# A change to a kernel

A Trainium2 kernel in Tile for eight cores. Each change is traced through the code before it is run; then its result is given, and at the end why.

## The inputs

From the reference program:

~~~python
kernel_name = 'mk_flamingo_gated_d1_seqx_r4_ea8c8d'
~~~

The reference program's inputs, by name, type and shape, before any split over the cores:

~~~text
x: bfloat16 [8, 256, 1024]
ctx_4096: bfloat16 [8, 256, 1024]
g_xattn: bfloat16 [1]
g_ffn: bfloat16 [1]
L0_ffn_rmsnorm_weight: bfloat16 [1024]
L0_ffn_Wg: bfloat16 [2752, 1024]
L0_ffn_Wu: bfloat16 [2752, 1024]
L0_ffn_Wd: bfloat16 [1024, 2752]
~~~

## The kernel

This version passes the check below.

~~~python
from contextlib import ExitStack
import itertools
import numpy as np
import concourse.bass as bass
from concourse import mybir
from concourse.libnrt import PhysicalAddress
from concourse.replica_groups import get_dma_mask_from_physical, logical_to_physical_core_id
BF = mybir.dt.bfloat16
F32 = mybir.dt.float32
F16 = mybir.dt.float16
ALU = mybir.AluOpType
ACTF = mybir.ActivationFunctionType
AX = mybir.AxisListType
ENG = mybir.EngineType
CORES = ("core_a", "core_b", "hbm")
GROUPS = [list(range(8))]
L, D, I = 256, 1024, 2752
RI = I // 8
LO = RI - 256
NB = 22
M16 = 1536.0
M32 = 12582912.0
def input_shard_spec():
    return {
        "x": (CORES, None, None),
        "ctx_4096": (CORES, None, None),
        "L0_ffn_Wg": (CORES, None),
        "L0_ffn_Wu": (CORES, None),
        "L0_ffn_Wd": (CORES, None),
    }
def _tables():
    t = np.arange(L)[:, None].astype(np.float64)
    k = np.arange(128)[None, :].astype(np.float64)
    fer = np.cos(2 * np.pi * k * t / 256) / 16
    fer[:, 0] = ((-1.0) ** np.arange(L)) / 16
    fei = -np.sin(2 * np.pi * k * t / 256) / 16
    fei[:, 0] = 0
    w = 2 * np.pi * (2 * k + 1) / 512
    for_ = np.cos(w * t) / 16
    foi = -np.sin(w * t) / 16
    forj, foij = for_.copy(), foi.copy()
    forj[255] -= for_.sum(0)
    foij[255] -= foi.sum(0)
    p = np.arange(L)[None, :].astype(np.float64)
    kk = np.arange(128)[:, None].astype(np.float64)
    ger = np.cos(2 * np.pi * kk * p / 256)
    ger[0] = 0.5 * ((-1.0) ** np.arange(L))
    gei = -np.sin(2 * np.pi * kk * p / 256)
    gei[0] = 0
    wo = 2 * np.pi * (2 * kk + 1) / 512
    gor = np.cos(wo * p)
    goi = -np.sin(wo * p)
    lin = np.full((L,), 1.0 / 512)
    lin[255] += 0.5
    two = lambda ms: [h for m in ms for h in (m[:128], m[128:])]
    fwd = np.concatenate(two((fer, fei, forj, foij, for_, foi)), axis=1)
    inv = np.concatenate([ger, gei, -gei, gor, goi, lin.reshape(2, 128).T], axis=1)
    return fwd.astype(np.float16), inv.astype(np.float16)
def kernel(tc, ins, outs):
    nc = tc.nc
    V, S, T, G = nc.vector, nc.scalar, nc.tensor, nc.gpsimd
    x, ctx = ins["x"], ins["ctx_4096"]
    wgd, wud, wdd = ins["L0_ffn_Wg"], ins["L0_ffn_Wu"], ins["L0_ffn_Wd"]
    out = outs[0]
    fwd_np, inv_np = _tables()
    fwd_d = nc.inline_tensor(fwd_np, name="dft_fwd")
    inv_d = nc.inline_tensor(inv_np, name="dft_inv")
    id16_d = nc.inline_tensor(np.eye(128, dtype=np.float16), name="id16")
    NR = (128, 128, LO)
    ws_d = [nc.dram_tensor(f"ws_d{k}", [2, 8 * NR[k]], F32) for k in range(3)]
    wsd_d = nc.dram_tensor("wsd_d", [D, 1], F32)
    with ExitStack() as es:
        consts = es.enter_context(tc.sbuf_pool(name="consts", bufs=1))
        ps = es.enter_context(tc.psum_pool(name="ps", bufs=1))
        def bank(tag, shape=(128, 512), dt=F32):
            return ps.tile(list(shape), dt, name=tag, bufs=2)
        ID = consts.tile([128, 128], F16, name="id16")
        wrm = consts.tile([128, D], BF, name="wrm")
        gv = consts.tile([128, 2], BF, name="gv")
        x1 = consts.tile([128, 2, D], F32, name="x1")
        qT = [[consts.tile([128, 4, 128], BF, name=f"qT{t}{h}") for h in range(2)] for t in range(2)]
        ln = consts.tile([128, 2, D], F16, name="ln")
        th = consts.tile([128, 2], F32, name="th")
        halfm = consts.tile([128, 2], F32, name="halfm")
        wsc = consts.tile([128, 8], F32, name="wsc")
        amx = consts.tile([128, 8], F32, name="amx")
        sq = consts.tile([128, 2], F32, name="sq")
        wsb = [consts.tile([128, 2, 1024], F32, name="wsb0"), None, None]
        snd = [consts.tile([128, 2, 8, NR[k]], BF, name=f"snd{k}") for k in range(3)]
        raws = [consts.tile([128, 2, D], BF, name=f"raw{k}", tag=f"raw{min(k, 1)}") for k in (0, 2)]
        raws = [raws[0], None, raws[1]]
        wtsA = es.enter_context(tc.sbuf_pool(name="wtsA", bufs=1, side="right"))
        wt0 = wtsA.tile([128, 8, 2, 8, 128], BF, name="wt0", tag="wt0")
        wts2 = tc.alloc_tile_pool(name="wts2", bufs=1, side="right")
        wt1 = wts2.tile([128, 8, 2, 8, 128], BF, name="wt1")
        wtl = wts2.tile([128, 16, 8 * LO], BF, name="wtl")
        wt01 = [wt0, wt1]
        attn = tc.alloc_tile_pool(name="attn", bufs=1)
        fwd = attn.tile([128, 12, 128], F16, name="fwd")
        inv_t = attn.tile([128, 5 * L + 2], F16, name="inv")
        inv = inv_t[:, 0:5 * L].rearrange("p (a b) -> p a b", a=5)
        linth = attn.tile([128, 2], F16, name="linth")
        xb = attn.tile([128, 2, D], BF, name="xb")
        cb = attn.tile([128, 2, D], BF, name="cb")
        FER, FEI, FORJ, FOIJ, FOR, FOI = [(fwd[:, 2 * i, :], fwd[:, 2 * i + 1, :]) for i in range(6)]
        GER, GEI, GEIN, GOR, GOI = range(5)
        for t in range(2):
            for h in range(2):
                (nc.sync if h == 0 else nc.scalar).dma_start(out=xb[:, t, 512 * h:512 * h + 512], in_=x[0, 128 * t:128 * t + 128, 512 * h:512 * h + 512])
        nc.sync.dma_start(out=cb[:, 0, :], in_=ctx[0, 0:128, :])
        nc.scalar.dma_start(out=fwd[:, 0:4, :], in_=fwd_d[:, 0:512].rearrange("p (a b) -> p a b", a=4))
        nc.sync.dma_start(out=cb[:, 1, :], in_=ctx[0, 128:256, :])
        nc.sync.dma_start(out=raws[0][:, 0, :], in_=wgd[0:128, :])
        nc.scalar.dma_start(out=gv[:, 0:1], in_=ins["g_xattn"][:].partition_broadcast(128))
        nc.scalar.dma_start(out=gv[:, 1:2], in_=ins["g_ffn"][:].partition_broadcast(128))
        nc.sync.dma_start(out=inv_t[:], in_=inv_d[:, :])
        nc.sync.dma_start(out=raws[0][:, 1, :], in_=wud[0:128, :])
        nc.sync.dma_start(out=ID[:], in_=id16_d[:, :])
        nc.sync.dma_start(out=fwd[:, 4:12, :], in_=fwd_d[:, 512:1536].rearrange("p (a b) -> p a b", a=8))
        nc.sync.dma_start(out=wrm[:], in_=ins["L0_ffn_rmsnorm_weight"][:].partition_broadcast(128))
        nc.sync.dma_start(out=raws[2][0:LO, 0, :], in_=wgd[256:RI, :])
        nc.sync.dma_start(out=raws[2][0:LO, 1, :], in_=wud[256:RI, :])
        G.memset(halfm[:], -0.5)
        wz = attn.tile([128, 512], BF, name="wz")
        G.memset(wz[:], 0.0)
        ms = es.enter_context(tc.manual_schedule(engines={ENG.PE, ENG.DVE, ENG.Activation, ENG.Pool}))
        wcm = tc.collective(replica_groups=GROUPS, shared_outs=[wt0[:], wt1[:], wtl[:]] + [w[:, :] for w in ws_d], sems=6, stream="w")
        cc = wcm.__enter__()
        def warm(n):
            pb = bank("pb")
            for _ in range(n):
                T.matmul(pb[:], lhsT=wz[:, 0:128], rhs=wz[:], start=True, stop=True)
        S.activation(th[:], halfm[:], ACTF.Tanh)
        warm(10)
        def absmax(k, g):
            n = NR[k]
            c = slice(2 * k + g, 2 * k + g + 1)
            V.tensor_reduce(amx[0:n, c], raws[k][0:n, g, :], AX.X, ALU.max, apply_absolute_value=True)
            V.tensor_scalar(wsc[0:n, c], amx[0:n, c], 1.0 / 127.0, 1e-8, ALU.mult, ALU.max)
            V.reciprocal(amx[0:n, c], wsc[0:n, c])
        def absmax0(g):
            c = slice(g, g + 1)
            V.tensor_reduce(amx[:, c], raws[0][:, g, :], AX.X, ALU.max, apply_absolute_value=True)
            yield
            V.tensor_scalar(wsc[:, c], amx[:, c], 1.0 / 127.0, 1e-8, ALU.mult, ALU.max)
            yield
            V.reciprocal(amx[:, c], wsc[:, c])
            yield
        def wquant(k, g, pool):
            n = NR[k]
            c = 2 * k + g
            wq = pool if isinstance(pool, bass.AP) else pool.tile([128, D], F16, name="wq", bufs=2)
            if (k, g) == (0, 0):
                G.tensor_scalar(wq[0:n, :], raws[k][0:n, g, :], amx[0:n, c:c + 1], M16, ALU.mult, ALU.add)
            else:
                S.activation(wq[0:n, :], raws[k][0:n, g, :], ACTF.Copy, bias=M16, scale=amx[0:n, c:c + 1])
            return wq
        def wtrans(k, wq):
            n = NR[k]
            pt = bank("pc", [128, 8, 128], F16)
            for d in range(8):
                T.transpose(pt[:, d, 0:n], wq[0:n, 128 * d:128 * d + 128], ID[0:n, 0:n])
            return pt
        def wevac(k, g, pt):
            S.activation(snd[k][:, g, :, :], pt[:, :, 0:NR[k]], ACTF.Copy, bias=-M16)
        def wsend_s(k):
            n = NR[k]
            for g in range(2):
                cc.remote_dma_broadcast_einops(ws_d[k][g:g + 1, :].rearrange("o (r n) -> (r n) o", n=n), wsc[0:n, 2 * k + g:2 * k + g + 1],
                                               remote_sem=cc.sems[3 + k], repeat="R c g -> S (R c) g")
            cc.wait_inc(cc.sems[3 + k], 32, acquire=[ws_d[k][:, :]])
            nc.sync.dma_start(out=wsb[k][:].rearrange("p g i -> p (g i)"),
                              in_=ws_d[k][:, :].rearrange("g i -> (g i)").partition_broadcast(128))
        def wsend(k):
            if k < 2:
                cc.remote_dma_broadcast_einops(wt01[k][:].rearrange("p r a b c -> p r (a b c)"), snd[k][:].rearrange("p a b c -> p (a b c)"),
                                               remote_sem=cc.sems[k], repeat="R p f -> S p R f")
            else:
                for g in range(2):
                    cc.remote_dma_broadcast_einops(wtl[:, 8 * g:8 * g + 8, :], snd[2][:, g, :, :],
                                                   remote_sem=cc.sems[2], repeat="R p b c -> S p b (R c)")
            cc.wait_inc(cc.sems[k], 16 if k < 2 else 32, acquire=[(wt01[k] if k < 2 else wtl)[:]])
        rot = itertools.cycle(("pa", "pd"))
        def dftmm(mat, src, cs):
            w = cs.stop - cs.start
            pb = bank(next(rot))
            for t in range(2):
                T.matmul(pb[:, 0:w], lhsT=mat[t], rhs=src[:, t, cs], start=(t == 0), stop=(t == 1))
            return pb[:, 0:w]
        ke = attn.tile([128, 2, D], F16, name="ke")
        uo = attn.tile([128, 2, D], F16, name="uo")
        qe = attn.tile([128, 2, D], F16, name="qe")
        xn = attn.tile([128, 2, D], F16, name="xn")
        aT = xn
        st1 = consts.tile([128, 2, 2, 6], F32, name="st1")
        mv1 = consts.tile([128, 2, 2], F32, name="mv1")
        rs1 = consts.tile([128, 2], F32, name="rs1")
        H2 = [slice(0, 512), slice(512, 1024)]
        CH = [slice(0, 512), slice(512, 1024)]
        def ln1(t):
            V.bn_aggr(mv1[:, t, :], st1[:, t, :, :].rearrange("p a b -> p (a b)"))
            yield
            V.tensor_scalar(rs1[:, t:t + 1], mv1[:, t, 1:2], 1e-5, None, ALU.add)
            G.tensor_tensor(rs1[:, t:t + 1], rs1[:, t:t + 1], halfm[:, 0:1], ALU.pow)
            yield
        def ln1s(t, h):
            V.bn_stats(st1[:, t, h, :], xb[:, t, 512 * h:512 * h + 512])
        l0, l1 = ln1(0), ln1(1)
        ln1s(0, 0)
        ln1s(0, 1)
        next(l0)
        ln1s(1, 0)
        next(l0)
        ln1s(1, 1)
        next(l1)
        next(l1)
        def kdft(c):
            for m, mat in enumerate((FER, FEI)):
                S.copy(ke[:, m, H2[c]], dftmm(mat, cb, H2[c]))
        pc4 = [attn.tile([128, 4, 512], F16, name=f"pc4{c}") for c in range(2)]
        def qdft(c):
            for m, mat in enumerate((FER, FEI)):
                S.copy(qe[:, m, H2[c]], dftmm(mat, xn, H2[c]))
        def outer(eng, out_, ab, bb, cols, m=slice(0, 2)):
            w = cols.stop - cols.start
            nm_ = m.stop - m.start
            eng.tensor_tensor(out_[:, 2 * m.start:2 * m.stop, cols].rearrange("p (m n) c -> p m n c", n=2),
                              ab[:, m, cols].unsqueeze(2).broadcast_to([128, nm_, 2, w]),
                              bb[:, :, cols].unsqueeze(1).broadcast_to([128, nm_, 2, w]), ALU.mult)
        def qprod(eng, c, cols):
            outer(eng, pc4[c], qe[:, :, H2[c]], ke[:, :, H2[c]], cols)
        def corr(jp):
            cp = bank("pb", [128, 2, L])
            for jj in range(2):
                j = 2 * jp + jj
                c, o = j // 4, 128 * (j % 4)
                for i, gi in enumerate((GER, GEIN, GEI, GER)):
                    T.matmul(cp[:, jj, :], lhsT=pc4[c][:, i, o:o + 128], rhs=inv[:, gi, :], start=(i == 0), stop=(i == 3))
            return cp
        tks = {}
        def tkA(j, co):
            m8 = attn.tile([128, 2, 16], F32, name="m8", bufs=2)
            for jj in range(2):
                V.max(m8[:, jj, 0:8], co[:, jj, :])
                yield
            tks[j] = [co, m8]
        def tkB(j):
            co, m8 = tks[j]
            nb = attn.tile([128, 2], F32, name="nb", bufs=2)
            e = attn.tile([128, 2, L], F16, name="e", bufs=2)
            mr = attn.tile([128, 2, L], F32, name="mr", bufs=2)
            V.tensor_scalar(nb[:], m8[:, :, 0], -2.0, None, ALU.mult)
            for jj in range(2):
                V.match_replace(mr[:, jj, :], m8[:, jj, 0:8], co[:, jj, :], -3.0e38)
            for jj in range(2):
                S.activation(e[:, jj, :], co[:, jj, :], ACTF.Exp, bias=nb[:, jj:jj + 1], scale=2.0)
            for jj in range(2):
                V.max(m8[:, jj, 8:16], mr[:, jj, :])
            tks[j].append(e)
        def tkC(j, eng):
            co, m8, e = tks[j]
            sm_ = attn.tile([128, 2], F32, name="sms", bufs=2)
            rc = attn.tile([128, 2], F32, name="rc", bufs=2)
            a = attn.tile([128, 2, L], F16, name="a", bufs=2)
            dg = attn.tile([128, 2, 128], F16, name="dg", bufs=2)
            for jj in range(2):
                V.scalar_tensor_tensor(a[:, jj, :], co[:, jj, :], m8[:, jj, 10:11], e[:, jj, :], ALU.is_ge, ALU.mult, accum_out=sm_[:, jj:jj + 1])
            V.reciprocal(rc[:], sm_[:])
            for jj in range(2):
                if eng is G:
                    G.tensor_scalar(dg[:, jj, :], IDT[:], rc[:, jj:jj + 1], 1.0, ALU.mult, ALU.mult)
                else:
                    eng.tensor_scalar(dg[:, jj, :], IDT[:], rc[:, jj:jj + 1], None, ALU.mult)
            tks[j] = (a, dg)
        def atr(j):
            a, dg = tks[j]
            pt = bank("pa", [128, 2, 2, 128])
            for jj in range(2):
                for h in range(2):
                    T.matmul(pt[:, h, jj, :], lhsT=a[:, jj, 128 * h:128 * h + 128], rhs=dg[:, jj, :], start=True, stop=True)
            S.copy(aT[:, :, 256 * j:256 * j + 256], pt[:].rearrange("p h j c -> p h (j c)"))
        def udft(c):
            for m, mat in enumerate((FORJ, FOIJ)):
                S.copy(uo[:, m, H2[c]], dftmm(mat, cb, H2[c]))
        AE = [attn.tile([128, 4, 512], F16, name="ae0")[:], qe[:].rearrange("p a (b c) -> p (a b) c", b=2)]
        PP = [attn.tile([128, 8, 512], F16, name=f"pp{c}")[:] for c in range(2)]
        def adft(j, h):
            c, cs = j // 2, slice(256 * (j % 2), 256 * (j % 2) + 256)
            pt = bank("pa", [128, 2, 256])
            for m in range(2):
                for t in range(2):
                    T.matmul(pt[:, m, :], lhsT=((FER, FEI), (FOR, FOI))[h][m][t], rhs=aT[:, t, 256 * j:256 * j + 256], start=(t == 0), stop=(t == 1))
            S.copy(AE[c][:, 2 * h:2 * h + 2, cs], pt[:])
        def aprod(eng, j, lo, hi):
            c = j // 2
            cols = slice(256 * (j % 2) + lo, 256 * (j % 2) + hi)
            ae, pp = AE[c], PP[c]
            outer(eng, pp[:, 0:4, :], ke[:, :, CH[c]], ae[:, 0:2, :], cols)
            outer(eng, pp[:, 4:8, :], uo[:, :, CH[c]], ae[:, 2:4, :], cols)
            eng.tensor_tensor(pp[:, 2::4, cols], pp[:, 2::4, cols], pp[:, 1::4, cols], ALU.subtract)
            eng.tensor_tensor(pp[:, 0::4, cols], pp[:, 0::4, cols], pp[:, 3::4, cols], ALU.add)
        st2 = consts.tile([128, 2, 2, 6], F32, name="st2")
        mv2 = consts.tile([128, 2, 2], F32, name="mv2")
        rr = consts.tile([128, 2], F32, name="rr")
        rr8 = consts.tile([128, 2], F32, name="rr8")
        nm = consts.tile([128, 2], F32, name="nm")
        mt = consts.tile([128, 2], F32, name="mt")
        dmy = consts.tile([128, 2], F32, name="dmy")
        iq = consts.tile([128, 2], F32, name="iq")
        pos = {}
        def oinit(c, tag):
            pos[c] = [bank(tag), bank(tag)]
            for t in range(2):
                T.matmul(pos[c][t][:], lhsT=ID[:], rhs=xb[:, t, CH[c]], start=True, stop=False)
                for i in range(2):
                    T.matmul(pos[c][t][:], lhsT=linth[:, i:i + 1].broadcast_to([128, 128]), rhs=cb[:, i, CH[c]], start=False, stop=False)
        def oinv(j):
            c, cs = j // 2, slice(256 * (j % 2), 256 * (j % 2) + 256)
            for t in range(2):
                for i, (gi, pi) in enumerate(((GEI, 2), (GOI, 6), (GER, 0), (GOR, 4))):
                    T.matmul(pos[c][t][:, cs], lhsT=inv[:, gi, 128 * t:128 * t + 128], rhs=PP[c][:, pi, cs], start=False, stop=(i == 3 and j % 2 == 1))
        def x1stats(t, q):
            V.bn_stats(st2[:, t, q, :], pos[q][t][:])
        def xnorm(t):
            V.tensor_scalar(xn[:, t, :], xb[:, t, :], mv1[:, t, 0:1], rs1[:, t:t + 1], ALU.subtract, ALU.mult)
        kdft(0)
        xnorm(0)
        xnorm(1)
        qdft(0)
        wq0 = []
        for _ in absmax0(0):
            pass
        wq0.append(wquant(0, 0, attn))
        su_ = absmax0(1)
        qprod(V, 0, slice(0, 256))
        qprod(V, 0, slice(256, 512))
        next(su_)
        kdft(1)
        qdft(1)
        rot = itertools.repeat("pa")
        co0 = corr(0)
        S.activation(th[:], gv[:], ACTF.Tanh)
        G.tensor_scalar(linth[:], inv_t[:, 5 * L:5 * L + 2], th[:, 0:1], 1.0, ALU.mult, ALU.mult)
        IDT = attn.tile([128, 128], F16, name="idt")
        G.tensor_scalar(IDT[:], ID[:], th[:, 0:1], 1.0, ALU.mult, ALU.mult)
        ta = tkA(0, co0)
        next(ta)
        next(su_)
        next(ta)
        next(su_)
        for _ in ta:
            pass
        wq0.append(wquant(0, 1, attn))
        wsend_s(0)
        qprod(G, 1, slice(192, 512))
        co1 = corr(1)
        tkB(0)
        pts = [wtrans(0, wq0[0])]
        udft(0)
        pts.append(wtrans(0, wq0[1]))
        wevac(0, 0, pts[0])
        wevac(0, 1, pts[1])
        for _ in tkA(1, co1):
            pass
        tkC(0, G)
        qprod(V, 1, slice(0, 192))
        wsend(0)
        oinit(0, "pd")
        co2 = corr(2)
        tkB(1)
        atr(0)
        for _ in tkA(2, co2):
            pass
        tkC(1, G)
        udft(1)
        adft(0, 0)
        co3 = corr(3)
        adft(0, 1)
        tkB(2)
        aprod(G, 0, 0, 256)
        atr(1)
        for _ in tkA(3, co3):
            pass
        tkC(2, G)
        adft(1, 0)
        adft(1, 1)
        tkB(3)
        oinit(1, "pc")
        tkC(3, V)
        atr(2)
        adft(2, 0)
        adft(2, 1)
        atr(3)
        aprod(V, 1, 0, 256)
        oinv(0)
        adft(3, 0)
        adft(3, 1)
        aprod(G, 2, 192, 256)
        aprod(V, 2, 0, 192)
        oinv(1)
        S.activation(dmy[:], th[:], ACTF.Silu)
        for t in range(2):
            S.copy(x1[:, t, CH[0]], pos[0][t][:])
        aprod(G, 3, 208, 256)
        aprod(V, 3, 0, 208)
        oinv(2)
        oinv(3)
        warm(14)
        pos2 = pos[1]
        def lnq(t):
            c = slice(t, t + 1)
            V.tensor_reduce(mt[:, c], ln[:, t, :], AX.X, ALU.max, apply_absolute_value=True)
            V.reciprocal(iq[:, c], mt[:, c])
            V.tensor_scalar(iq[:, c], iq[:, c], 127.0, rr8[:, c], ALU.mult, ALU.min)
            V.tensor_scalar(ln[:, t, :], ln[:, t, :], iq[:, c], M16, ALU.mult, ALU.add)
        def qtrans(t):
            pt = [bank("pb" if t else "pc", [128, 8, 128], F16) for h in range(2)]
            for d in range(8):
                T.transpose(pt[d // 4][:, d % 4, :], ln[:, t, 128 * d:128 * d + 128], ID[:])
            for h in range(2):
                S.activation(qT[t][h][:], pt[h][:, 0:4, :], ACTF.Copy, bias=-M16)
        def agg(t):
            c = slice(t, t + 1)
            V.bn_aggr(mv2[:, t, :], st2[:, t, :, :].rearrange("p a b -> p (a b)"))
            V.tensor_scalar(nm[:, c], mv2[:, t, 0:1], -1.0, None, ALU.mult)
            V.tensor_scalar(rr[:, c], mv2[:, t, 1:2], 1.0 + 1e-6, 1e-11, ALU.mult, ALU.add)
            G.tensor_tensor(rr[:, c], rr[:, c], halfm[:, 0:1], ALU.pow)
            G.tensor_scalar(rr8[:, c], rr[:, c], 1e8, 1.0, ALU.mult, ALU.mult)
        for t in range(2):
            x1stats(t, 0)
        x1stats(0, 1)
        agg(0)
        S.copy(x1[:, 0, 512:1024], pos2[0][:])
        S.activation(ln[:, 0, 0:512], x1[:, 0, 0:512], ACTF.Identity, bias=nm[:, 0:1])
        S.copy(x1[:, 1, 512:1024], pos2[1][:])
        V.scalar_tensor_tensor(ln[:, 0, 512:1024], x1[:, 0, 512:1024], mv2[:, 0, 0:1], wrm[:, 512:1024], ALU.subtract, ALU.mult)
        V.tensor_tensor(ln[:, 0, 0:512], ln[:, 0, 0:512], wrm[:, 0:512], ALU.mult)
        lnq(0)
        x1stats(1, 1)
        agg(1)
        qtrans(0)
        S.activation(ln[:, 1, :], x1[:, 1, :], ACTF.Identity, bias=nm[:, 1:2])
        attn.release()
        ffn = es.enter_context(tc.sbuf_pool(name="ffn", bufs=1, reuse_waits="tile"))
        wsb[2] = ffn.tile([128, 2, 8 * LO], F32, name="wsbl")
        wsb[1] = ffn.tile([128, 2, 1024], F32, name="wsb1")
        hb = ffn.tile([128, 2, I], F16, name="hb")
        q2T = ffn.tile([128, 2, NB, 128], BF, name="q2T")
        rawd = ffn.tile([128, I], BF, name="rawd")
        wdq = ffn.tile([128, I], F16, name="wdq")
        sndd = ffn.tile([128, NB, 128], BF, name="sndd")
        wdtB = ffn.tile([128, 8, 6, 128], BF, name="wdtB")
        mxp = ffn.tile([128, 2, 6], F32, name="mxp")
        m2 = ffn.tile([128, 2], F32, name="m2")
        s2 = ffn.tile([128, 2], F32, name="s2")
        i2 = ffn.tile([128, 2], F32, name="i2")
        dax = ffn.tile([128, 4], F32, name="dax")
        raws[1] = consts.tile([128, 2, D], BF, name="raw1b", tag="raw0")
        nc.sync.dma_start(out=raws[1][:, 0, :], in_=wgd[128:256, :])
        nc.sync.dma_start(out=raws[1][:, 1, :], in_=wud[128:256, :])
        nc.sync.dma_start(out=rawd[:], in_=wdd[:, :])
        G.memset(sndd[64:128, NB - 1, :], 0.0)
        def gmm(k, t, o, w, g):
            pb = bank("pd" if g else "pa")
            for d in range(8):
                if k < 2:
                    T.matmul(pb[:, 0:w].rearrange("p (r c) -> p r c", c=128), lhsT=qT[t][d // 4][:, d % 4, :],
                             rhs=wt01[k][:, o // 128:(o + w) // 128, g, d, :], start=(d == 0), stop=(d == 7))
                else:
                    T.matmul(pb[:, 0:w], lhsT=qT[t][d // 4][:, d % 4, :], rhs=wtl[:, 8 * g + d, o:o + w], start=(d == 0), stop=(d == 7))
            return pb
        BASE = (0, 1024, 2048)
        CI = {(0, 0): 0, (0, 512): 1, (1, 0): 2, (1, 512): 3, (2, 0): 4, (2, 352): 5}
        def gact(k, t, o, w, pg):
            gs = ffn.tile([128, 512], F32, name="gs", bufs=2)
            sg = ffn.tile([128, 512], F32, name="sg", bufs=2)
            V.scalar_tensor_tensor(gs[:, 0:w], pg[:, 0:w], sq[:, t:t + 1], wsb[k][:, 0, o:o + w], ALU.mult, ALU.mult)
            S.activation(sg[:, 0:w], gs[:, 0:w], ACTF.Silu)
            G.tensor_tensor(sg[:, 0:w], sg[:, 0:w], wsb[k][:, 1, o:o + w], ALU.mult)
            return sg
        def uact(k, t, o, w, pu, sg):
            hs = hb[:, t, BASE[k] + o:BASE[k] + o + w]
            V.scalar_tensor_tensor(hs, pu[:, 0:w], sq[:, t:t + 1], sg[:, 0:w], ALU.mult, ALU.mult)
            V.tensor_reduce(mxp[:, t, CI[(k, o)]:CI[(k, o)] + 1], hs, AX.X, ALU.max, apply_absolute_value=True)
        dsrc = rawd[:].rearrange("p (r c) -> p r c", r=8)
        def wd_absmax(k):
            V.tensor_reduce(dax[:, k:k + 1], rawd[:, (0, 1024, 2048)[k]:(1024, 2048, I)[k]], AX.X, ALU.max, apply_absolute_value=True)
        def wd_scale():
            V.tensor_reduce(amx[:, 6:7], dax[:, 0:3], AX.X, ALU.max)
            V.tensor_scalar(wsc[:, 6:7], amx[:, 6:7], 1.0 / 127.0, 1e-8, ALU.mult, ALU.max)
            V.reciprocal(amx[:, 6:7], wsc[:, 6:7])
        def wd_quant(k):
            n = NR[k]
            V.tensor_scalar(wdq[:, 1024 * k:1024 * k + 8 * n].rearrange("p (r c) -> p r c", r=8),
                            dsrc[:, :, 128 * k:128 * k + n], amx[:, 6:7], M16, ALU.mult, ALU.add)
        def tr22(src, j0, dst):
            nj = min(8, NB - j0)
            pt = bank("pb" if j0 == 8 else "pc", [128, 8, 128], F16)
            for j in range(nj):
                n = 128 if j0 + j < 21 else 64
                T.transpose(pt[0:n, j, :], src[:, 128 * (j0 + j):128 * (j0 + j) + n], ID[:])
            if j0 + nj == NB:
                S.activation(dst[:, j0:NB - 1, :], pt[:, 0:nj - 1, :], ACTF.Copy, bias=-M16)
                S.activation(dst[0:64, NB - 1, :], pt[0:64, nj - 1, :], ACTF.Copy, bias=-M16)
            else:
                S.activation(dst[:, j0:j0 + nj, :], pt[:, 0:nj, :], ACTF.Copy, bias=-M16)
        def q2quant(t):
            c = slice(t, t + 1)
            V.tensor_reduce(m2[:, c], mxp[:, t, :], AX.X, ALU.max)
            V.tensor_scalar(s2[:, c], m2[:, c], 1.0 / 127.0, 1e-8, ALU.mult, ALU.max)
            V.reciprocal(i2[:, c], s2[:, c])
            for a, b in ((0, 1024), (1024, 2048), (2048, I)):
                V.tensor_scalar(hb[:, t, a:b], hb[:, t, a:b], i2[:, c], M16, ALU.mult, ALU.add)
        def q2trans(t):
            for j0 in (0, 8, 16):
                tr22(hb[:, t, :], j0, q2T[:, t, :, :])
        st = {}
        def sqs():
            V.tensor_tensor(sq[:], mt[:], rr[:], ALU.mult)
            V.tensor_scalar(sq[:], sq[:], 1.0 / 127.0, 1e-8, ALU.mult, ALU.max)
        def after(n):
            if n == 0:
                st["wq2"] = []
                for g in range(2):
                    absmax(2, g)
                    st["wq2"].append(wquant(2, g, ffn))
                wsend_s(2)
                V.tensor_tensor(ln[:, 1, :], ln[:, 1, :], wrm[:], ALU.mult)
                lnq(1)
                sqs()
                pts = [wtrans(2, st["wq2"][g]) for g in range(2)]
                for g in range(2):
                    wevac(2, g, pts[g])
                wsend(2)
                qtrans(1)
                st["wq1"] = []
                for g in range(2):
                    absmax(1, g)
                    st["wq1"].append(wquant(1, g, wdq[:, 1024 * g:1024 * g + 1024]))
                wsend_s(1)
            if n == 2:
                pts = [wtrans(1, st["wq1"][g]) for g in range(2)]
                for g in range(2):
                    wevac(1, g, pts[g])
                wsend(1)
            if n in (1, 2, 3):
                wd_absmax(n - 1)
            if n == 3:
                wd_scale()
            if n == 4:
                for k in range(3):
                    wd_quant(k)
            if n == 5:
                tr22(wdq[:], 0, sndd)
            if n == 6:
                tr22(wdq[:], 8, sndd)
            if n == 7:
                tr22(wdq[:], 16, sndd)
                wcm.__exit__(None, None, None)
                wdtA = st["wdtA"] = wtsA.tile([128, 8, 16, 128], BF, name="wdtA", tag="wt0")
                with tc.collective(replica_groups=GROUPS, shared_outs=[wdtA[:], wdtB[:], wsd_d[:, :]], sems=3, stream="w") as cd:
                    cd.remote_dma_broadcast_einops(wsd_d[:, :], wsc[:, 6:7], remote_sem=cd.sems[1], repeat="R p f -> S (R p) f")
                    cd.remote_dma_broadcast_einops(wdtA[:].rearrange("p r b c -> p r (b c)"),
                                                   sndd[:, 0:16, :].rearrange("p b c -> p (b c)"), remote_sem=cd.sems[0], repeat="R p f -> S p R f")
                    cd.remote_dma_broadcast_einops(wdtB[:].rearrange("p r b c -> p r (b c)"),
                                                   sndd[:, 16:22, :].rearrange("p b c -> p (b c)"), remote_sem=cd.sems[2], repeat="R p f -> S p R f")
                    cd.wait_inc(cd.sems[1], 16, acquire=[wsd_d[:, :]])
                    cd.wait_inc(cd.sems[0], 16, acquire=[wdtA[:]])
                    cd.wait_inc(cd.sems[2], 16, acquire=[wdtB[:]])
            if n == 9:
                q2quant(0)
            if n == 10:
                q2trans(0)
        units = [(k, t, o, w) for k, t in ((0, 0), (0, 1), (2, 0), (2, 1), (1, 0), (1, 1))
                 for o, w in (((0, 512), (512, 512)) if k < 2 else ((0, 352), (352, 352)))]
        pend = None
        for n, (k, t, o, w) in enumerate(units):
            pg = gmm(k, t, o, w, 0)
            if n == 0:
                pu = gmm(k, t, o, w, 1)
                after(0)
            sg = gact(k, t, o, w, pg)
            if pend:
                uact(*pend)
            if 0 < n < 4:
                after(n)
            if n:
                pu = gmm(k, t, o, w, 1)
            pend = (k, t, o, w, pu, sg)
            if n in (9, 11):
                uact(*pend)
                pend = None
            if n >= 4:
                after(n)
        wts2.release()
        wdtA = st["wdtA"]
        tail = es.enter_context(tc.sbuf_pool(name="tail", bufs=1, side="right"))
        wsd_bc = tail.tile([128, D], F32, name="wsd_bc")
        nc.sync.dma_start(out=wsd_bc[:], in_=wsd_d[:, :].rearrange("d o -> (d o)").partition_broadcast(128))
        q2quant(1)
        V.tensor_scalar(wsd_bc[:], wsd_bc[:], th[:, 1:2], None, ALU.mult)
        GRP = [(0, 0, 512), (0, 512, 512), (1, 0, 512), (1, 512, 256), (1, 768, 256)]
        ob = tail.tile([128, 2, D], BF, name="ob")
        gat = [tail.tile([128, 8, w], BF, name=f"gat{i}") for i, (t, o, w) in enumerate(GRP)]
        with tc.collective(replica_groups=GROUPS, shared_outs=[g[:] for g in gat], sems=len(GRP), stream="o") as co:
            for i, (t, o, w) in enumerate(GRP):
                hs = slice(o, o + w)
                po = bank("pd" if i % 2 else "pa")
                r0, r1 = o // 128, (o + w) // 128
                for j in range(NB):
                    n = 128 if j < 21 else 64
                    rhs = wdtA[0:n, r0:r1, j, :] if j < 16 else wdtB[0:n, r0:r1, j - 16, :]
                    T.matmul(po[:, 0:w].rearrange("p (r c) -> p r c", c=128), lhsT=q2T[0:n, t, j, :], rhs=rhs, start=(j == 0), stop=(j == NB - 1))
                if i == 0:
                    q2trans(1)
                y = tail.tile([128, 512], F32, name="yo", bufs=2)
                V.scalar_tensor_tensor(y[:, 0:w], po[:, 0:w], s2[:, t:t + 1], wsd_bc[:, hs], ALU.mult, ALU.mult)
                V.tensor_tensor(ob[:, t, hs], y[:, 0:w], x1[:, t, hs], ALU.add)
            for arm in tc.SwitchCoreId([ENG.Pool, ENG.SP]):
                rank = arm.logical % 8
                root = logical_to_physical_core_id(arm.logical - rank, arm.node_id_4, trn_type="TRN2")
                pa = PhysicalAddress.from_phys(root)
                if rank == 0:
                    co.wait_entry_barrier(synchronizes=[g[:] for g in gat])
                for i, (t, o, w) in enumerate(GRP):
                    if rank:
                        co.remote_dma(gat[i][:, rank, :], ob[:, t, o:o + w], remote_sem=co.sems[i], pid=pa.pnc, routing_id=pa.rid,
                                      dma_engine_mask=get_dma_mask_from_physical(arm.pa.phys, root))
                    else:
                        nc.sync.dma_start(out=out[0, 128 * t:128 * t + 128, o:o + w], in_=ob[:, t, o:o + w])
                        total = sum(bin(get_dma_mask_from_physical(logical_to_physical_core_id(arm.logical + r, arm.node_id_4, trn_type="TRN2"), root)).count("1")
                                    for r in range(1, 8))
                        co.wait_inc(co.sems[i], total, acquire=[gat[i][:]])
                        nc.sync.dma_start(out=out[1:8, 128 * t:128 * t + 128, o:o + w].rearrange("b p c -> p b c"), in_=gat[i][:, 1:8, :])
~~~

## The check

Each version is built for the chip and then run in the instruction-level simulator with its race detector on. The run must end, and the outputs must be finite and agree with the reference within bounds. A version can fail by a data race, a semaphore race, a deadlock, NaN or inf, wrong values, a read of memory that it has not written, or a refusal by the build. The simulator fills memory that was never written with NaN and refuses most reads of bytes that still belong to an earlier tile. Tile gives a tile its slot at its first write; tiles of one tag take their slots in the order in which the code first writes them, while other ready work may be reordered; a deadlock over slots is found when the kernel is built. The race detector takes semaphore waits and drains, with what follows from them, as order. Queue order serves between TensorE's matmuls and transposes, except in the row-tile case below; on another engine it does not order a compute instruction's write after an earlier compute instruction's read, whatever the distance. It also counts as data races, when nothing orders them, two engines on one PSUM bank and 32-partition quadrant, reads included; two matmuls from different row tiles of one tiling mode into one bank and quadrant; and two Pool instructions in which different Q7 cores both read or both write the same 16 partitions, the cores being counted from each operand's start partition. A wait on an engine's compute instruction covers its earlier compute instructions. Most reads of SBUF or PSUM bytes last written under another tensor's name are refused, padding included.

## Change 1, to the kernel above

~~~diff
--- before.py
+++ after.py
@@ -82,6 +82,7 @@
         ln = consts.tile([128, 2, D], F16, name="ln")
         th = consts.tile([128, 2], F32, name="th")
         halfm = consts.tile([128, 2], F32, name="halfm")
+        c127 = consts.tile([128, 1], F32, name="c127")
         wsc = consts.tile([128, 8], F32, name="wsc")
         amx = consts.tile([128, 8], F32, name="amx")
         sq = consts.tile([128, 2], F32, name="sq")
@@ -121,6 +122,7 @@
         nc.sync.dma_start(out=raws[2][0:LO, 0, :], in_=wgd[256:RI, :])
         nc.sync.dma_start(out=raws[2][0:LO, 1, :], in_=wud[256:RI, :])
         G.memset(halfm[:], -0.5)
+        G.memset(c127[:], 127.0)
         wz = attn.tile([128, 512], BF, name="wz")
         G.memset(wz[:], 0.0)
         ms = es.enter_context(tc.manual_schedule(engines={ENG.PE, ENG.DVE, ENG.Activation, ENG.Pool}))
@@ -244,7 +246,7 @@
                 V.max(m8[:, jj, 0:8], co[:, jj, :])
                 yield
             tks[j] = [co, m8]
-        def tkB(j):
+        def tkB(j, hook=None):
             co, m8 = tks[j]
             nb = attn.tile([128, 2], F32, name="nb", bufs=2)
             e = attn.tile([128, 2, L], F16, name="e", bufs=2)
@@ -252,19 +254,24 @@
             V.tensor_scalar(nb[:], m8[:, :, 0], -2.0, None, ALU.mult)
             for jj in range(2):
                 V.match_replace(mr[:, jj, :], m8[:, jj, 0:8], co[:, jj, :], -3.0e38)
+                if hook and jj == 0:
+                    hook()
             for jj in range(2):
                 S.activation(e[:, jj, :], co[:, jj, :], ACTF.Exp, bias=nb[:, jj:jj + 1], scale=2.0)
             for jj in range(2):
                 V.max(m8[:, jj, 8:16], mr[:, jj, :])
             tks[j].append(e)
-        def tkC(j, eng):
+        def tkC(j):
             co, m8, e = tks[j]
             sm_ = attn.tile([128, 2], F32, name="sms", bufs=2)
+            a = attn.tile([128, 2, L], F16, name="a", bufs=2)
+            for jj in range(2):
+                V.scalar_tensor_tensor(a[:, jj, :], co[:, jj, :], m8[:, jj, 10:11], e[:, jj, :], ALU.is_ge, ALU.mult, accum_out=sm_[:, jj:jj + 1])
+            tks[j] = (a, sm_)
+        def tkD(j, eng):
+            a, sm_ = tks[j]
             rc = attn.tile([128, 2], F32, name="rc", bufs=2)
-            a = attn.tile([128, 2, L], F16, name="a", bufs=2)
             dg = attn.tile([128, 2, 128], F16, name="dg", bufs=2)
-            for jj in range(2):
-                V.scalar_tensor_tensor(a[:, jj, :], co[:, jj, :], m8[:, jj, 10:11], e[:, jj, :], ALU.is_ge, ALU.mult, accum_out=sm_[:, jj:jj + 1])
             V.reciprocal(rc[:], sm_[:])
             for jj in range(2):
                 if eng is G:
@@ -291,12 +298,16 @@
                 for t in range(2):
                     T.matmul(pt[:, m, :], lhsT=((FER, FEI), (FOR, FOI))[h][m][t], rhs=aT[:, t, 256 * j:256 * j + 256], start=(t == 0), stop=(t == 1))
             S.copy(AE[c][:, 2 * h:2 * h + 2, cs], pt[:])
-        def aprod(eng, j, lo, hi):
+        def aprod(eng, j, lo, hi, parts=(0, 1, 2)):
             c = j // 2
             cols = slice(256 * (j % 2) + lo, 256 * (j % 2) + hi)
             ae, pp = AE[c], PP[c]
-            outer(eng, pp[:, 0:4, :], ke[:, :, CH[c]], ae[:, 0:2, :], cols)
-            outer(eng, pp[:, 4:8, :], uo[:, :, CH[c]], ae[:, 2:4, :], cols)
+            if 0 in parts:
+                outer(eng, pp[:, 0:4, :], ke[:, :, CH[c]], ae[:, 0:2, :], cols)
+            if 1 in parts:
+                outer(eng, pp[:, 4:8, :], uo[:, :, CH[c]], ae[:, 2:4, :], cols)
+            if 2 not in parts:
+                return
             eng.tensor_tensor(pp[:, 2::4, cols], pp[:, 2::4, cols], pp[:, 1::4, cols], ALU.subtract)
             eng.tensor_tensor(pp[:, 0::4, cols], pp[:, 0::4, cols], pp[:, 3::4, cols], ALU.add)
         st2 = consts.tile([128, 2, 2, 6], F32, name="st2")
@@ -308,9 +319,10 @@
         dmy = consts.tile([128, 2], F32, name="dmy")
         iq = consts.tile([128, 2], F32, name="iq")
         pos = {}
-        def oinit(c, tag):
-            pos[c] = [bank(tag), bank(tag)]
-            for t in range(2):
+        def oinit(c, tag, ts=(0, 1)):
+            if c not in pos:
+                pos[c] = [bank(tag), bank(tag)]
+            for t in ts:
                 T.matmul(pos[c][t][:], lhsT=ID[:], rhs=xb[:, t, CH[c]], start=True, stop=False)
                 for i in range(2):
                     T.matmul(pos[c][t][:], lhsT=linth[:, i:i + 1].broadcast_to([128, 128]), rhs=cb[:, i, CH[c]], start=False, stop=False)
@@ -320,7 +332,7 @@
                 for i, (gi, pi) in enumerate(((GEI, 2), (GOI, 6), (GER, 0), (GOR, 4))):
                     T.matmul(pos[c][t][:, cs], lhsT=inv[:, gi, 128 * t:128 * t + 128], rhs=PP[c][:, pi, cs], start=False, stop=(i == 3 and j % 2 == 1))
         def x1stats(t, q):
-            V.bn_stats(st2[:, t, q, :], pos[q][t][:])
+            V.bn_stats(st2[:, t, q, :], x1[:, 1, 0:512] if (t, q) == (1, 0) else pos[q][t][:])
         def xnorm(t):
             V.tensor_scalar(xn[:, t, :], xb[:, t, :], mv1[:, t, 0:1], rs1[:, t:t + 1], ALU.subtract, ALU.mult)
         kdft(0)
@@ -362,8 +374,9 @@
         wevac(0, 1, pts[1])
         for _ in tkA(1, co1):
             pass
-        tkC(0, G)
+        tkC(0)
         qprod(V, 1, slice(0, 192))
+        tkD(0, G)
         wsend(0)
         oinit(0, "pd")
         co2 = corr(2)
@@ -371,48 +384,52 @@
         atr(0)
         for _ in tkA(2, co2):
             pass
-        tkC(1, G)
+        tkC(1)
         udft(1)
         adft(0, 0)
         co3 = corr(3)
-        adft(0, 1)
-        tkB(2)
+        tkB(2, lambda: tkD(1, G))
         aprod(G, 0, 0, 256)
         atr(1)
+        adft(0, 1)
         for _ in tkA(3, co3):
             pass
-        tkC(2, G)
+        tkC(2)
         adft(1, 0)
         adft(1, 1)
-        tkB(3)
-        oinit(1, "pc")
-        tkC(3, V)
+        oinit(1, "pc", (0,))
+        tkB(3, lambda: tkD(2, V))
         atr(2)
+        aprod(V, 1, 0, 256, (0,))
+        tkC(3)
+        tkD(3, V)
         adft(2, 0)
         adft(2, 1)
+        oinit(1, "pc", (1,))
         atr(3)
-        aprod(V, 1, 0, 256)
+        aprod(V, 1, 0, 256, (1, 2))
         oinv(0)
         adft(3, 0)
         adft(3, 1)
-        aprod(G, 2, 192, 256)
-        aprod(V, 2, 0, 192)
+        aprod(G, 2, 208, 256)
+        aprod(V, 2, 0, 208)
         oinv(1)
         S.activation(dmy[:], th[:], ACTF.Silu)
+        aprod(G, 3, 224, 256)
+        aprod(V, 3, 0, 224)
+        oinv(2)
+        oinv(3)
+        x1stats(0, 0)
         for t in range(2):
             S.copy(x1[:, t, CH[0]], pos[0][t][:])
-        aprod(G, 3, 208, 256)
-        aprod(V, 3, 0, 208)
-        oinv(2)
-        oinv(3)
         warm(14)
         pos2 = pos[1]
         def lnq(t):
             c = slice(t, t + 1)
             V.tensor_reduce(mt[:, c], ln[:, t, :], AX.X, ALU.max, apply_absolute_value=True)
-            V.reciprocal(iq[:, c], mt[:, c])
-            V.tensor_scalar(iq[:, c], iq[:, c], 127.0, rr8[:, c], ALU.mult, ALU.min)
-            V.tensor_scalar(ln[:, t, :], ln[:, t, :], iq[:, c], M16, ALU.mult, ALU.add)
+            V.scalar_tensor_tensor(iq[:, c], c127[:], mt[:, c], rr8[:, c], ALU.divide, ALU.min)
+            for h in range(2):
+                V.tensor_scalar(ln[:, t, H2[h]], ln[:, t, H2[h]], iq[:, c], M16, ALU.mult, ALU.add)
         def qtrans(t):
             pt = [bank("pb" if t else "pc", [128, 8, 128], F16) for h in range(2)]
             for d in range(8):
@@ -426,17 +443,16 @@
             V.tensor_scalar(rr[:, c], mv2[:, t, 1:2], 1.0 + 1e-6, 1e-11, ALU.mult, ALU.add)
             G.tensor_tensor(rr[:, c], rr[:, c], halfm[:, 0:1], ALU.pow)
             G.tensor_scalar(rr8[:, c], rr[:, c], 1e8, 1.0, ALU.mult, ALU.mult)
-        for t in range(2):
-            x1stats(t, 0)
         x1stats(0, 1)
         agg(0)
+        S.activation(ln[:, 0, 0:512], x1[:, 0, 0:512], ACTF.Identity, bias=nm[:, 0:1])
+        V.scalar_tensor_tensor(ln[:, 0, 512:1024], pos2[0][:], mv2[:, 0, 0:1], wrm[:, 512:1024], ALU.subtract, ALU.mult)
         S.copy(x1[:, 0, 512:1024], pos2[0][:])
-        S.activation(ln[:, 0, 0:512], x1[:, 0, 0:512], ACTF.Identity, bias=nm[:, 0:1])
-        S.copy(x1[:, 1, 512:1024], pos2[1][:])
-        V.scalar_tensor_tensor(ln[:, 0, 512:1024], x1[:, 0, 512:1024], mv2[:, 0, 0:1], wrm[:, 512:1024], ALU.subtract, ALU.mult)
         V.tensor_tensor(ln[:, 0, 0:512], ln[:, 0, 0:512], wrm[:, 0:512], ALU.mult)
         lnq(0)
+        x1stats(1, 0)
         x1stats(1, 1)
+        S.copy(x1[:, 1, 512:1024], pos2[1][:])
         agg(1)
         qtrans(0)
         S.activation(ln[:, 1, :], x1[:, 1, :], ACTF.Identity, bias=nm[:, 1:2])
~~~

### Trace

1. The diff, hunk by hunk.
 - `c127`: new [128,1] F32 tile in `consts`, memset to 127.0 on Pool.
 - `tkB` takes a `hook`, called after the first `match_replace`.
 - `tkC` is split. `tkC(j)` writes `a` and `sms`; `tkD(j, eng)` writes `rc` and `dg`.
 - `aprod` takes `parts`: 0 multiplies with `ae[:, 0:2]`, 1 with `ae[:, 2:4]`, 2 combines.
 - `oinit` takes `ts`; the two banks of `pos[c]` are named at the first call.
 - `x1stats(1, 0)` reads `x1[:, 1, 0:512]` instead of PSUM.
 - The attention sequence is reordered: `tkD` calls, `adft(0, 1)`, `oinit(1, "pc", ...)`, `aprod` column splits, the `pos[0]` copies.
 - `lnq` replaces two small operations by one divide/min, and quantizes in halves.
 - The second norm reads `pos2[0]` directly on Vector; the copies into `x1` move.

2. `c127`. `G.memset(c127[:], 127.0)` writes all 128 partitions of one column before any use. In `V.scalar_tensor_tensor(iq[:, c], c127[:], mt[:, c], rr8[:, c], ALU.divide, ALU.min)` the result is min(127/mt, rr8), where the old lines gave min((1/mt)*127, rr8). All operands are F32 in SBUF starting at partition 0, so no pair of inputs starts in different quadrants. Growth is 4 bytes per partition. Closed.

3. Do the split `tkC`/`tkD` slots cycle without a deadlock? Each tag has `bufs=2`.
 - `sms`: tile 2 is first written in `tkC(2)` and needs `tkD(0)`, which is earlier. Tile 3 in `tkC(3)` needs `tkD(1)`, called in the hook of `tkB(2)`, also earlier.
 - `a`: tile 2 needs `atr(0)` and tile 3 needs `atr(1)`; both precede.
 - `dg`: tile 2, in the hook of `tkB(3)`, needs `atr(0)`; tile 3 needs `atr(1)`. Both precede.
 - `m8` and `e`: tile 2 needs `tkC(0)`, tile 3 needs `tkC(1)`. Both precede.
 The Python state agrees: `tks[j]` is a list in `tkB`, a triple in `tkC`, `(a, sm_)` in `tkD`, `(a, dg)` in `atr`. For j=1 the order is `tkC(1)`, `tkD(1)`, `atr(1)`; for j=3, `tkC(3)`, `tkD(3)`, `atr(3)`. No cycle is formed.

4. PSUM tags. `pb`: co2 needs co0 free, whose last reader is `tkC(0)`, before `corr(2)`; co3 needs co1, last read in `tkC(1)`, before `corr(3)`; `warm(14)` follows `tkC(2)`. `pc`: the two `wtrans` tiles are evacuated before `oinit(1, "pc", (0,))`; bank 0 of `pos[1]` is written there, bank 1 at `ts=(1,)`, with no other `pc` tile between. `qtrans(0)` needs both free; their last readers, the Vector reads and the two `S.copy` lines, are written before it. `pd` for `gmm` needs `pos[0]`, read last by the copies into `x1`. All three tags close on line order.

5. `pos[1][1]` is initialised before its accumulations? `oinit(1, "pc", (1,))` stands before `oinv(2)`, which is the first `oinv` to touch `pos[1]`. `start=True` on the `ID` matmul clears the bank; the later matmuls use `start=False`. The two banks are separate tiles, so neither clear touches the other, as the Trainium skill's PSUM page limits the clear to the output's own bank.

6. `adft` against `aprod` for j=0. The writer of `AE[0]` is `S.copy(AE[c][:, 2 * h:2 * h + 2, cs], pt[:])`. For j=0, `cs` is 0:256: h=0 writes planes 0:2, h=1 writes planes 2:4. Before the change both calls stood before `aprod(G, 0, 0, 256)`. The new code order is `adft(0, 0)`, `co3 = corr(3)`, `tkB(2, lambda: tkD(1, G))`, `aprod(G, 0, 0, 256)`, `atr(1)`, `adft(0, 1)`.
 `aprod(G, 0, 0, 256)` carries the default `parts=(0, 1, 2)`. Part 0 reads `ae[:, 0:2, 0:256]`, written by `adft(0, 0)`. Part 1 runs `outer(eng, pp[:, 4:8, :], uo[:, :, CH[c]], ae[:, 2:4, :], cols)` and reads planes 2 and 3, columns 0 to 255.

7. Could an earlier line have filled those planes? `AE[0]` is its own tile, `attn.tile([128, 4, 512], F16, name="ae0")`; only `AE[1]` aliases `qe`. The only writer of `AE[0]` is `adft`, and before this point only `adft(0, 0)` has run. Can the dependency tracking move `adft(0, 1)` ahead? Dependencies follow the order in which lines are traced: the later copy becomes a write after a read and waits for Pool, not the reverse; and `ms = ... tc.manual_schedule(...)` names Pool, Activation and PE. So Pool reads 2 × 256 fp16 elements per partition that nothing has written.

8. What do those bytes hold? `ae0` has its slot from the write in `adft(0, 0)`, so the tile is live and only half filled. The `attn` pool is the first on its side after `consts`, so no earlier tile left data there; the simulator has NaN in them. The product would put NaN into `pp[:, 4:8, 0:256]`, the combining steps would spread it to planes 2 and 6 and 0 and 4, and `oinv(0)` would accumulate it. The read comes first, on every schedule and on every core.

9. The other reordered products. `aprod(V, 1, 0, 256, (0,))` reads planes 0:2 of columns 256:512, written by `adft(1, 0)` earlier; `(1, 2)` follows `adft(1, 1)`. `aprod(G, 2, 208, 256)` with `aprod(V, 2, 0, 208)` covers 0:256 after both `adft(2, h)`; j=3 with 224 does likewise. Only j=0 has its reader ahead of its writer.

10. The norm tail. `x1stats(1, 0)` reads `x1[:, 1, 0:512]` after the copies of `pos[0]`. `V.scalar_tensor_tensor(ln[:, 0, 512:1024], pos2[0][:], ...)` has one PSUM tensor input, `wrm` being in SBUF, and the following `S.copy` of the same bank is on another engine but within one tile, where the bank tracking serializes the pair. In `lnq` the halves of `H2` cover all 1024 columns. Closed.

11. Weighing. Slots, banks, the new divide and the tail close on printed lines. The one fault is certain: `aprod(G, 0, 0, 256)` now stands before `adft(0, 1)` and consumes planes 2 and 3 of `ae0` unwritten. The forecast is a failure by a read of never-written memory; NaN further on would be the symptom of that read.

Verdict before the run: it reads memory that it has not written, or goes out of bounds (chance of passing: 3 in 100).

### Result

The version read memory that it had not written, or went out of bounds.

~~~text
concourse.bass_interp.WorkerFailure: Worker process crashed during simulation: 2 (exit code 1), 3 (exit code 1), 5 (exit code 1), 6 (exit code 1), 7 (exit code 1), 8 (exit code 1)
Worker 2 raised RuntimeError: Attempt to read data for sbuf tensor ae0_195 (id: 45) accessed memory that's uninitialized
(The other workers' errors are in this exception's `raised`, and on stderr.)
~~~

## Trying a fix

Steps 6 to 8 found it: `ae0_195` is `AE[0]`, whose planes 2 and 3 `aprod(G, 0, 0, 256)` reads before `adft(0, 1)`. Splitting by `parts`, as for j=1, keeps the early product and the new matmul order, and delays only the reader.

~~~diff
--- before.py
+++ after.py
@@ -390,7 +390,8 @@
         co3 = corr(3)
         tkB(2, lambda: tkD(1, G))
-        aprod(G, 0, 0, 256)
+        aprod(G, 0, 0, 256, (0,))
         atr(1)
         adft(0, 1)
+        aprod(G, 0, 0, 256, (1, 2))
         for _ in tkA(3, co3):
             pass
~~~

Part 0 needs only planes 0 and 1 from `adft(0, 0)`; parts 1 and 2 now follow the copy that fills planes 2 and 3, and still precede `oinv(0)`. `uo` for these columns comes from `udft(0)`. No tile or slot is added, and all Pool operands start at partition 0. The remaining risk is a fault in the reordered norm tail or the divide, which the stopped run may have hidden; their lines read as sound. Chance of passing: 91 in 100.

The patched version stopped with an error in the simulator.

~~~text
concourse.bass_interp.WorkerFailure: Worker process crashed during simulation: 1 (exit code 1), 2 (exit code 1), 3 (exit code 1), 4 (exit code 1), 5 (exit code 1), 6 (exit code 1), 7 (exit code 1), 8 (exit code 1)
Worker 1 raised NotImplementedError: DVE TensorScalarPtr wait:S[Pool_88]>=27 out=[dt.float32@iq_205_set:[[2, 128], [1, 1]]] in=[dt.float32@c127_111_set:[[1, 128], [1, 1]], dt.float32@mt_203_set:[[2, 128], [1, 1]], dt.float32@rr8_201_set:[[2, 128], [1, 1]]] op0=AluOpType.divide reverse0=False op1=AluOpType.min reverse1=False apply_transpose=False is_tensor_scalar_addr=False is_scalar_tensor_tensor=True is_tensor_tensor_scan=False negate_second_output=False  update:S[DVE_88]++1 layer=timed_kernel: divide has no VectorE implementation on trn2 (neuron-cc rejects it); use GpSimd
(The other workers' errors are in this exception's `raised`, and on stderr.)
~~~

### A second try, on top of the first

The first cause was right and its patch held: `ae0_195` is gone from the printed message, and worker 1 has reached `lnq`, behind all of attention. A second fault shows, which the first hid and step 2 passed. The refused instruction is the change's `V.scalar_tensor_tensor(iq[:, c], c127[:], mt[:, c], rr8[:, c], ALU.divide, ALU.min)`: its inputs are `c127_111`, `mt_203` and `rr8_201`, its output `iq_205`, and `op0=AluOpType.divide` has no VectorE implementation on trn2. The repair must give min(127/mt, rr8) from operations Vector has. The reciprocal, then multiply by 127 and min with `rr8`, did this in the passing kernel. Moving the divide to Pool, as the message suggests, would rest on a form no printed run has shown. `c127` then has no reader and goes; `lnq` keeps its halves. No other printed line uses `ALU.divide`.

~~~diff
--- before.py
+++ after.py
@@ -83,5 +83,4 @@
         th = consts.tile([128, 2], F32, name="th")
         halfm = consts.tile([128, 2], F32, name="halfm")
-        c127 = consts.tile([128, 1], F32, name="c127")
         wsc = consts.tile([128, 8], F32, name="wsc")
         amx = consts.tile([128, 8], F32, name="amx")
@@ -123,5 +122,4 @@
         nc.sync.dma_start(out=raws[2][0:LO, 1, :], in_=wud[256:RI, :])
         G.memset(halfm[:], -0.5)
-        G.memset(c127[:], 127.0)
         wz = attn.tile([128, 512], BF, name="wz")
         G.memset(wz[:], 0.0)
@@ -429,5 +427,6 @@
             c = slice(t, t + 1)
             V.tensor_reduce(mt[:, c], ln[:, t, :], AX.X, ALU.max, apply_absolute_value=True)
-            V.scalar_tensor_tensor(iq[:, c], c127[:], mt[:, c], rr8[:, c], ALU.divide, ALU.min)
+            V.reciprocal(iq[:, c], mt[:, c])
+            V.tensor_scalar(iq[:, c], iq[:, c], 127.0, rr8[:, c], ALU.mult, ALU.min)
             for h in range(2):
                 V.tensor_scalar(ln[:, t, H2[h]], ln[:, t, H2[h]], iq[:, c], M16, ALU.mult, ALU.add)
~~~

Both restored lines ran in the passing kernel with the same tiles, dtypes and engine, so the refusal goes and the scale is the old one. `consts` returns to its former size. The two halves of `H2` still quantize all 1024 columns. What remains is the stretch after `lnq(0)`: `x1stats(1, 0)` from `x1`, the moved copy of `pos2[1]`, and the bank hand-over to `qtrans(0)`. These read as sound but have not yet run to the end. Chance of passing: 92 in 100.

The patched version passed the check.

The run confirms that both faults are gone and that the kept slot split, column splits and norm tail run to the end with values within bounds; the patched version was not run on a chip. The patch cures both faults. It gives up the single divide/min operation and `c127`. No run tested the three hunks of the second try one by one; of them only the one in `lnq` removes the refused instruction, and the other two drop a tile that nothing reads any more.

## Why change 1 failed

Tile takes dependencies from the order in which lines are traced, so a later copy can only wait for an earlier read and never feed it. The rule comes from the code's order and the first message. In the original kernel `adft(0, 1)` stood before `tkB(2)` and the product, and that protected it. By the code a chip would be harmed too: Pool would multiply whatever bytes lay in planes 2 and 3, and `oinv(0)` would add the result (not run).

The second fault has its own rule: an operation must exist on the engine that is given it, whatever its operands are. That rule comes from the second message. By that message the vendor's compiler refuses such an instruction, so it would not reach a chip that way. The original `lnq` was protected because it asked Vector for a reciprocal, a multiply and a min where the change asks for a divide and a min.

The trace in hindsight. Steps 6 and 7 decided the first fault: one writer of the planes, traced after the reader.

Step 8 is false in "spread it to planes 2 and 6 and 0 and 4". Part 0 fills planes 0 to 3 from written data, so 2 minus 1 and 0 plus 3 stay clean. Only 6 (minus 5) and 4 (plus 7) take unwritten data, besides 5 and 7. Its "only half filled" is false too: `adft(0, 0)` writes 2 × 256 of the tile's 4 × 512 elements per partition, a quarter; half holds only for columns 0 to 255.

Step 2 closed too early. It compared the value of the divide and placed its operands, but did not ask whether Vector has that operation. Step 11 repeats this in "the new divide" and in "The one fault". Step 2 also counts the data alone: Tile pads an SBUF slot, so `c127` takes more than 4 bytes per partition.

The first result shows that the failing version built, so its slots were accepted. The build accepted the divide as well, and the simulator refused it only when a core reached it. The patched version keeps the slot split, the halves in `lnq` and the reordered tail, which ran to the end with values within bounds. The values that a divide would give were never computed.

To carry over. When a product is moved earlier past one of several producers that each fill part of its operand, list the planes that every sub-call reads and check that each producer is still traced before it. When operations are fused into a new one, check that its engine has each ALU operation before checking the arithmetic.
